# A change to a kernel

A Trainium2 kernel in raw Bass. Each change is traced through the code before it is run; then its result is given, and at the end why.

## The inputs

The reference program's inputs, by name, type and shape:

~~~text
x: float32 [128, 64, 128]
ctx_1024: float32 [128, 64, 128]
mask_1x1xSxS2_if1: int32 [1, 1, 64, 64]
mask_BxS2_if1: int32 [128, 64]
g_xattn: float32 [4]
g_ffn: float32 [4]
L0_xattn_Wq: float32 [128, 128]
L0_xattn_Wk: float32 [128, 128]
L0_xattn_Wv: float32 [128, 128]
L0_xattn_Wp: float32 [128, 128]
L0_xattn_bp: float32 [128]
L0_ffn_ln_gamma: float32 [128]
L0_ffn_ln_beta: float32 [128]
L0_ffn_router_w: float32 [8, 128]
L0_ffn_gate_up_w: float32 [8, 768, 128]
L0_ffn_down_w: float32 [8, 128, 384]
L0_ffn_shared_gate_up_w: float32 [256, 128]
L0_ffn_shared_down_w: float32 [128, 128]
L1_xattn_Wq: float32 [128, 128]
L1_xattn_bq: float32 [128]
L1_xattn_Wk: float32 [128, 128]
L1_xattn_bk: float32 [128]
L1_xattn_Wv: float32 [128, 128]
L1_xattn_bv: float32 [128]
L1_xattn_Wo: float32 [128, 128]
L1_xattn_bo: float32 [128]
L1_ffn_gate_w: float32 [8, 128]
L1_ffn_gate_b: float32 [8]
L1_ffn_rms_w: float32 [8]
L1_ffn_w1: float32 [8, 128, 256]
L1_ffn_b1: float32 [8, 256]
L1_ffn_w2: float32 [8, 256, 128]
L1_ffn_b2: float32 [8, 128]
L2_xattn_w_q: float32 [128, 128]
L2_xattn_w_k: float32 [128, 128]
L2_xattn_w_v: float32 [128, 128]
L2_xattn_w_o: float32 [128, 128]
L2_ffn_weight: float32 [128, 128]
L2_ffn_bias: float32 [128]
L3_xattn_Wq: float32 [16, 128, 8]
L3_xattn_bq: float32 [16, 8]
L3_xattn_Wk: float32 [16, 128, 8]
L3_xattn_bk: float32 [16, 8]
L3_xattn_Wv: float32 [16, 128, 8]
L3_xattn_bv: float32 [16, 8]
L3_xattn_Wo: float32 [128, 128]
L3_xattn_bo: float32 [128]
L3_ffn_router_w: float32 [8, 128]
L3_ffn_w1: float32 [8, 512, 128]
L3_ffn_b1: float32 [8, 512]
L3_ffn_w2: float32 [8, 128, 512]
L3_ffn_b2: float32 [8, 128]
~~~

## The kernel

This version passes the check below. Parts that the changes do not touch are left out, as marked.

~~~python
from contextlib import ExitStack
import numpy as np
import concourse.bass as bass
from concourse import mybir
F32 = mybir.dt.float32
F16 = mybir.dt.float16
BF16 = mybir.dt.bfloat16
F8 = mybir.dt.float8e4
I32 = mybir.dt.int32
ALU = mybir.AluOpType
ACT = mybir.ActivationFunctionType
AX = mybir.AxisListType.X
P = 128
BATCH, SEQ, D = 128, 64, 128
H, DH = 16, 8
TOK = BATCH * SEQ
TILES = TOK // P
LT = 4
CW = LT * P
CHUNKS = TILES // LT
NP = CHUNKS + 1
# ... lines 22 to 24 left out
PAIRS = H // 2
E = 8
EPS = 1e-5
NEG = 1e30
ATTN_SCALE = 1.0 / float(np.sqrt(np.float32(DH)))
GROUPS = {1: [2 * E]}
K0 = 4
# ... lines 32 to 36 left out
ATT = [0, 1, 3, 5]
FFP = {1: 2, 2: 4}
# ... lines 39 to 41 left out
SLOT = 256
NB = 2 * TOK // SLOT + E
XROWS = E * REGION + SLOT
YROWS = NB * SLOT
# ... lines 46 to 48 left out
WBUF = 3
def program(nc, a, out):
    xg = nc.dram_tensor("xg", (XROWS, D), F32, kind="Internal").ap()
    yg = nc.dram_tensor("yg", (YROWS, D), F32, kind="Internal").ap()
    with ExitStack() as ctx:
        def sb(name, shape, dt=F32):
            return ctx.enter_context(nc.sbuf_tensor(name, shape, dt))
# ... lines 56 to 58 left out
        def sem(name):
            sems[name] = ctx.enter_context(nc.semaphore(name))
            return sems[name]
# ... lines 62 to 77 left out
        ctxT = sb("ctxT", [P, 2, CW])
# ... lines 79 to 87 left out
        zeros = sb("zeros", [P, 2, D])
        gbo = sb("gbo", [P, D])
        aT = sb("aT", [P, CW])
        rden = sb("rden", [P, CW])
# ... lines 92 to 103 left out
        ve = sb("ve", [P, LT])
        rstd = sb("rstd", [P, LT])
# ... lines 106 to 113 stand in the diff
        rw = sb("rw", [P, 3, E])
        rbc = sb("rbc", [P, 4, E])
# ... lines 116 to 118 left out
        xin = sb("xin", [P, WBUF, 2, D])
        ysb = sb("ysb", [P, WBUF, 2, D])
# ... lines 121 to 145 left out
        psS = psum("psS", 1024)
        psT = psum("psT", 1024)
        psO = psum("psO", 512)
        psY = psum("psY", 512)
        psX = psum("psX", 512)
        psQ = psum("psQ", 512)
        psU = [psS[:, 0:512], psS[:, 512:1024], psT[:, 0:512], psT[:, 512:1024]]
        psG = [psO, psY]
        psB = [(psS, psO), (psT, psQ)]
        const_in, x_in, ctx_in, kexp_in = map(sem, ("const_in", "x_in", "ctx_in", "kexp_in"))
        watt_in, wffn_in, mask_in, out_done, x_rest = map(sem, ("watt_in", "wffn_in", "mask_in", "out_done", "x_rest"))
        init, setup, wq_ok, phase_done = map(sem, ("init", "setup", "wq_ok", "phase_done"))
        ln_mv, ln_eps, ln_rstd, ln_xn = map(sem, ("ln_mv", "ln_eps", "ln_rstd", "ln_xn"))
        xt_ps, xt_sb = map(sem, ("xt_ps", "xt_sb"))
# ... lines 160 to 165 stand in the diff
        for n in (1,):
            FF[n] = {k: sem(f"{k}{n}") for k in ("up_ps", "act_ok", "dn_ps", "g_done", "r_ps", "r_seq", "r_act", "r_exp")}
        MO = {}
# ... lines 169 to 179 stand in the diff
        zero_done, pad_done = map(sem, ("zero_done", "pad_done"))
        q8_ok, q16_ok, f_ps, f16_ok, fb_ok, x_f = map(sem, ("q8_ok", "q16_ok", "f_ps", "f16_ok", "fb_ok", "x_f"))
        CREDITED = [pt_ok, s_sub, t_ps, pv_ps, at_sb, y_ps, x_up, s_ps,
                    f_ps, f16_ok, fb_ok, q16_ok, x_f]
        for n in FF:
            CREDITED += [FF[n][k] for k in ("dn_ps", "g_done", "act_ok", "up_ps")]
        def val(i, u, per, plus):
            return per * u + plus if i is None else i * (2 * per) + (per * u + plus)
        def barrier(e, n):
            e.drain().then_inc(phase_done, 1)
            e.wait_ge(phase_done, 5 * (n + 1))
        def xs(i, u, t, n=1):
            if i is None:
                return x_sb[:, (u * LT + t) * D:(u * LT + t + n) * D]
            return x_sb[:, bass.ds(i * (2 * CW) + (u * LT + t) * D, n * D)]
        def v_ready(e, lay, i, u):
            if lay == 0:
                e.wait_ge(v_ok, val(i, u, 1, 1))
            else:
                e.wait_ge(q_ev, val(i, u, QUSES[lay], qbase(lay) + 2))
        def qbase(lay):
            return NP * sum(QUSES[:lay]) + (lay + 1 if lay else 0)
# ... lines 202 to 207 left out
        def _(sp):
            nconst = [0]
            def load(dst, src, s=const_in, **kw):
                sp.dma_start(dst, src, **kw).then_inc(s, 16)
                nconst[0] += s is const_in
# ... lines 213 to 219 left out
            load(b2[:, :], a["b2"])
            load(rw[:, :, :], a["rw"])
            load(rbc[:, :, :], a["rbc"].broadcast_to([P, 4, E]))
            load(bias2[:, :], a["L2_bias"].broadcast_to([P, D]))
            load(wqs[:, 0, :], a["L2_w"])
            load(tri[:, :], a["tri"])
# ... lines 226 to 232 stand in the diff
                load(w_att[:, 0:6 if lay == 0 else 4, :], a[f"watt{lay}"], watt_in)
                def load_ffn():
                    load(w_ffn[:, 0:a[f"wffn{lay}"].shape[1]], a[f"wffn{lay}"], wffn_in, max_dma_last_dim=8192)
# ... lines 236 to 241 stand in the diff
                    sp.dma_start(ctxT[:, u % 2, :], src).then_inc(ctx_in, 16)
                def spread_k(i, u):
                    b = u % 2
                    if lay == 0:
                        sp.wait_ge(kt_ok, val(i, u, 1, 1))
                    else:
                        sp.wait_ge(q_ev, val(i, u, QUSES[lay], qbase(lay) + 1))
                    for h in range(H):
                        sp.dma_start(kexp[DH * h:DH * h + DH, b, h % PAIRS, :], kT[DH * h:DH * h + DH, :]).then_inc(kexp_in, 16)
                def masks(i, u):
                    at = slice(u * LT, u * LT + LT) if i is None else bass.ds(sp.snap(i * (2 * LT) + u * LT), LT)
# ... lines 253 to 261 stand in the diff
                spread_k(None, 0)
# ... lines 263 to 281 stand in the diff
                for x in range(E):
                    row = sp.value_load(padrow[0:1, x:x + 1], min_val=0, max_val=E * REGION - SLOT)
                    sp.dma_start(xg[bass.ds(row, SLOT), :].rearrange("(t p) d -> p t d", p=P),
                                 zeros[:, :, :]).then_inc(pad_done, 16)
                sp.wait_ge(pad_done, 16 * E * (1 + lay // 3))
                sp.wait_ge(m["sc_done"], 16 * 2 * TILES)
                def rows_in(j):
                    b = j % WBUF
                    if j >= WBUF:
                        sp.wait_ge(m["t_ps"], j - WBUF + 1)
                    row = sp.value_load(table[0:1, j, 0:1], min_val=0, max_val=E * REGION)
                    sp.dma_start(xin[:, b, :, :], xg[bass.ds(row, SLOT), :].rearrange("(t p) d -> p t d", p=P))                        .then_inc(m[f"xl{b}"], 16)
                def weights_in(j):
                    b = j % WBUF
                    if j >= WBUF:
                        sp.wait_ge(m["dn_ps"], j - WBUF + 1)
                        if lay == 3:
# ... lines 299 to 317 stand in the diff
                    sp.wait_ge(MO[3]["c_ok"], u + 1)
                    sp.dma_start(out_t[:, u * LT:(u + 1) * LT, :],
                                 x_sb[:, u * CW:(u + 1) * CW].rearrange("p (t d) -> p t d", d=D)).then_inc(out_done, 16)
                sp.wait_ge(out_done, 16 * CHUNKS)
# ... lines 322 to 339 left out
        def _(pool):
            e = pool
            for s in CREDITED:
                e.sem_inc(s, K0)
# ... lines 344 to 367 left out
            def ln(ph, i, u):
                n = val(i, u, 1, ph * NP + 1)
                e.wait_ge(ln_mv, n)
                e.tensor_tensor(ve[:, :], mv[:, :, 1], eps[:, :], ALU.add).then_inc(ln_eps, 1)
                e.wait_ge(ln_eps, n)
                e.tensor_tensor(rstd[:, :], ve[:, :], mhalf[:, :], ALU.pow).then_inc(ln_rstd, 1)
# ... lines 374 to 380 left out
            def rope_k(i, u):
                rope(i, u, 0, v3(kT[:, :], 8), cosk[:, :].rearrange("p (a b) -> p a b", a=1).broadcast_to([P, 8, SEQ]),
                     sink[:, :].rearrange("p (a b) -> p a b", a=1).broadcast_to([P, 8, SEQ]), kt_ok, 0)
            def rope_v(i, u):
                rot = v3(kv_rot[:, :], 8)
                e.wait_ge(q_ev, val(i, u, 5, 4))
                e.tensor_tensor(v3(v32[:, :], 8), v3(v32[:, :], 8),
                                cosv[:, :].rearrange("p (a b) -> p a b", a=1).broadcast_to([P, 8, SEQ]), ALU.mult).then_inc(rope1, 1)
                e.tensor_tensor(rot, rot, sinv[:, :].rearrange("p (a b) -> p a b", a=1).broadcast_to([P, 8, SEQ]), ALU.mult)\
                    .then_inc(rope1, 1)
                e.wait_ge(rope1, val(i, u, 4, 4))
                if i is not None or u >= 2:
                    e.wait_ge(pv_ps, val(i, u - 1, LT, K0))
                for par in range(2):
                    rows_ = slice(64 * par, 64 * par + 64)
                    m = e.tensor_tensor(v2[rows_, u % 2, :, :].rearrange("p t (x y) -> p (t x) y", y=32)[:, :, DH * par:DH * par + DH],
                                    v3(v32[rows_, :], 64), v3(kv_rot[rows_, :], 64), ALU.add)
                m.then_inc(v_ok, 1)
            def x_bias(lay, i, u):
                if lay == 2:
                    return
                e.wait_ge(ln_xn, val(i, u, 1, ATT[lay] * NP + 1))
                e.tensor_tensor(v3(xs(i, u, 0, LT), LT), v3(xs(i, u, 0, LT), LT),
                                gbo[:, :].rearrange("p (a d) -> p a d", a=1).broadcast_to([P, LT, D]), ALU.add).then_inc(x_b, 1)
            def gather(lay, u):
                m = MO[lay]
                if u >= 2:
                    e.wait_ge(m["c_ok"], u - 1)
                for c in range(2):
                    for t in range(LT):
                        e.indirect_dma_start(
                            out=gio[:, u % 2, c * LT + t, :], out_offset=None, in_=yg,
                            in_offset=bass.IndirectOffsetOnAxis(
                                ap=posi[:, u // 2, c, (u % 2) * LT + t:(u % 2) * LT + t + 1], axis=0),
                            bounds_check=YROWS - 1).then_inc(m[f"gi{u % 2}"], 16)
            def attention(lay):
                if lay == 0:
                    rope_k(None, 0)
                if lay == 1:
                    gather(0, 0)
                    gather(0, 1)
                ln(ATT[lay], None, 0)
# ... lines 423 to 444 stand in the diff
                    e.wait_ge(zero_done, 16)
                def norm(g):
# ... lines 447 to 455 left out
                    e.tensor_tensor(mrstd[:, g % 2, :], mrstd[:, g % 2, :],
                                    mhalf[:, 0:1].broadcast_to([P, GT]), ALU.pow).then_inc(m["rstd"], 1)
# ... lines 458 to 476 left out
            def feed_forward(lay):
                ln(FFP[lay], None, 0)
                if lay == 1:
                    route1(None, 0)
                with e.Fori(0, CHUNKS // 2) as i:
                    for u in range(2):
# ... lines 483 to 492 stand in the diff
            feed_forward(1)
            barrier(e, 4)
# ... lines 495 to 497 left out
            barrier(e, 6)
            attention(3)
# ... lines 500 to 505 stand in the diff
        @block.scalar
        def _(act):
            e = act
            e.wait_ge(init, N_INIT)
            e.wait_ge(const_in, 16 * N_CONST)
            e.dma_start(xg[E * REGION:, :].rearrange("(t p) d -> p t d", p=P),
                        zeros[:, :, :]).then_inc(zero_done, 16)
            e.activation(tg[:, :], tg[:, :], ACT.Tanh).then_inc(setup, 1)
            def xt(ph, i, u):
                n = val(i, u, 1, ph * NP + 1)
                e.wait_ge(xt_ps, n)
                if i is not None or u >= 2:
                    if ph in ATT:
                        lay = ATT.index(ph)
                        e.wait_ge(q_ps, val(i, u - 1, QUSES[lay], qbase(lay)))
                    else:
                        e.wait_ge(FF[1]["up_ps"], val(i, u - 1, sum(GROUPS[1]), K0))
                e.activation(xT[:, u % 2, :], psX[:, :], ACT.Copy).then_inc(xt_sb, 1)
# ... lines 524 to 528 left out
            def k_out(lay, i, u):
                n0 = lay * NK
                if i is not None or u + n0 > 0:
                    e.wait_ge(kexp_in, val(i, u, 16 * H, 16 * H * n0))
                if i is not None or u >= 2:
                    e.wait_ge(s_ps, val(i, u - 1, LT, K0 + lay * NS))
                kw = {} if lay in (0, 2) else {"bias": vec[:, (1 if lay == 1 else 4):(2 if lay == 1 else 5)]}
                q_use(lay, i, u, 0, kT[:, :], **kw)
                if lay == 0:
                    if i is not None or u > 0:
                        e.wait_ge(v_ok, val(i, u, 1, 0))
                    q_use(lay, i, u, 1, kv_rot[:, :])
            def v_out(lay, i, u):
                if lay == 0:
                    if i is not None or u > 0:
                        e.wait_ge(v_ok, val(i, u, 1, 0))
# ... lines 545 to 549 left out
                if i is not None or u >= 2:
                    e.wait_ge(pv_ps, val(i, u - 1, LT, K0 + lay * TILES))
                for par in range(2):
                    rows_ = slice(64 * par, 64 * par + 64)
# ... lines 554 to 556 left out
            def q_out(lay, i, u):
                if i is not None or u >= 2:
                    e.wait_ge(s_ps, val(i, u - 1, LT, K0 + lay * NS))
                kw = {} if lay in (0, 2) else {"bias": vec[:, (8 if lay == 1 else 9):(9 if lay == 1 else 10)]}
                q_use(lay, i, u, QUSES[lay] - 1, qT[:, u % 2, :], scale=ATTN_SCALE, **kw)
            def exps(lay, i, u, s):
                e.wait_ge(s_sub, val(i, u, LT, K0 + lay * NS + s + 1))
                e.activation(sc[:, s % 2], sc[:, s % 2], ACT.Exp).then_inc(p_ok, 1)
            def p_high(lay, i, u, s):
# ... lines 566 to 571 stand in the diff
                if lay != 0:
                    e.activation(kv_rot[:, 0:P], ident[:, :], ACT.Identity, bias=vec[:, (2 if lay == 1 else 5):(3 if lay == 1 else 6)],
                                 scale=0.0).then_inc(bv_ok, 1)
                e.wait_ge(gb_ps, lay - lay // 3 + 1)
                e.activation(gbo[:, :], psX[:, 0:D], ACT.Copy, scale=tg[:, lay:lay + 1]).then_inc(gb_ok, 1)
            def attention(lay):
                bias_out(lay)
                k_out(lay, None, 0)
                v_out(lay, None, 0)
# ... lines 581 to 604 stand in the diff
                e.wait_ge(f["r_seq"], val(i, u, RSTEPS[1], REXP[1][0]))
                e.activation(rt[:, 4, :], rt[:, 3, :], ACT.Exp, scale=2.0 * float(np.sqrt(E))).then_inc(f["r_exp"], 1)
            def feed_forward(lay):
                if lay == 2:
                    return
                ph = FFP[lay]
                f, nb = FF[lay], sum(GROUPS[lay])
                def block_act(i, u, hb):
                    n = u * nb + hb
                    e.wait_ge(f["up_ps"], val(i, u, nb, K0 + hb + 1))
                    e.wait_ge(f["dn_ps"], val(i, u, nb, K0 + hb - 3))
                    e.activation(hbuf[:, n % 4, :], psU[n % 4], ACT.Gelu, bias=b1[:, hb:hb + 1]).then_inc(f["act_ok"], 1)
# ... lines 617 to 626 left out
            def dispatch(lay):
                m = MO[lay]
                def turned(g, c):
                    n = 2 * g + c
                    e.wait_ge(m["xt_ps"], n + 1)
                    if lay == 0:
# ... lines 633 to 635 left out
                        e.activation(xT[:, c, :], psX[:, :], ACT.Identity, bias=vec[:, 7:8], scale=vec[:, 6:7])\
                            .then_inc(m["xt_sb"], 1)
                    else:
                        if n >= 2:
                            e.wait_ge(m["r_ps"], g)
                        e.activation(xT[:, c, :], psX[:, :], ACT.Copy).then_inc(m["xt_sb"], 1)
# ... lines 642 to 661 left out
            def experts(lay):
# ... lines 663 to 673 left out
                for j in range(NB):
# ... lines 675 to 682 left out
                    else:
                        e.wait_ge(m["wl%d" % (j % WBUF)], 16 * (j // WBUF + 1))
                        if j >= 2:
                            e.wait_ge(m["dn_ps"], j - 1)
                        for k in range(n):
                            if k % 2 == 0:
                                e.wait_ge(m["up_ps"], 2 * j + k // 2 + 1)
                            act = e.activation(mh[:, b, k * SLOT:(k + 1) * SLOT], psB[b][0][:, k * SLOT:(k + 1) * SLOT],
                                               ACT.Gelu_apprx_tanh, bias=wg[:, j % WBUF, 1024 + k:1025 + k])
                        act.then_inc(m["act_ok"], 1)
# ... lines 693 to 716 left out
        def _(pe):
            e = pe
            e.wait_ge(init, N_INIT)
            e.wait_ge(const_in, 16 * N_CONST)
# ... lines 721 to 728 stand in the diff
                    m = e.transpose(psX[:, t * P:(t + 1) * P], xn[:, t, :], ident[:, :])
                m.then_inc(xt_ps, 1)
            def q_free(lay, i, u, j):
                n0 = qbase(lay) + j
# ... lines 733 to 739 stand in the diff
            def v_proj(lay, i, u):
                for j, w in enumerate((2, 5) if lay == 0 else (2,)):
                    q_free(lay, i, u, j + (2 if lay == 0 else 1))
                    for t in range(2 * LT):
                        for par in range(2):
                            m = e.matmul(psQ[64 * par:64 * par + 64, t * SEQ:(t + 1) * SEQ], ctxT[:, u % 2, t * SEQ:(t + 1) * SEQ],
                                         w_att[:, w, 64 * par:64 * par + 64], start=True, stop=True)
                    m.then_inc(q_ps, 1)
            def q_proj(lay, i, u):
                e.wait_ge(xt_sb, val(i, u, 1, ATT[lay] * NP + 1))
                q_free(lay, i, u, QUSES[lay] - 1)
                e.matmul(psQ[:, :], w_att[:, 0, :], xT[:, u % 2, :], start=True, stop=True).then_inc(q_ps, 1)
            def scores(lay, i, u, s):
                b = u % 2
                if s == 0:
                    e.wait_ge(kexp_in, val(i, u, 16 * H, 16 * H * (lay * NK + 1)))
                    e.wait_ge(q_ev, val(i, u, QUSES[lay], qbase(lay) + QUSES[lay]))
                e.wait_ge(s_sub, val(i, u, LT, K0 + lay * NS + s))
                masked = lay in (1, 2)
# ... lines 759 to 770 stand in the diff
                        m = e.matmul(psS[64 * half:64 * half + 64, 512 * k:512 * k + 512], qT[64 * k:64 * k + 64, b, c:c + SEQ],
                                     kexp[64 * k:64 * k + 64, b, :, c:c + SEQ], start=not masked, stop=True)
                m.then_inc(s_ps, 1)
            def p_turn(lay, i, u, s):
                e.wait_ge(p_ok, val(i, u, LT, lay * NS + s + 1))
                e.wait_ge(pt_ok, val(i, u, LT, lay * NT + s + K0))
                for r in range(PAIRS):
                    m = e.transpose(psT[:, r * P:(r + 1) * P], sc[:, s % 2, 2 * r:2 * r + 2, :].rearrange("p a b -> p (a b)"), ident[:, :])
                m.then_inc(t_ps, 1)
            def weigh(lay, i, u, s):
                b = u % 2
                if s == 0:
                    v_ready(e, lay, i, u)
                    e.wait_ge(at_sb, val(i, u, 1, lay * CHUNKS + K0))
                e.wait_ge(pt_ok, val(i, u, LT, lay * NT + s + 1 + K0))
# ... lines 786 to 797 left out
                m.then_inc(pv_ps, 1)
            def bias_row(lay):
# ... lines 800 to 803 left out
                    e.matmul(psX[:, 0:D], kv_rot[:, 0:P], w_att[:, 3, :], start=True, stop=False)
                e.matmul(psX[:, 0:D], ones[0:1, :], rows[0:1, lay, :], start=(lay == 0), stop=True).then_inc(gb_ps, 1)
# ... lines 806 to 812 stand in the diff
            def attention(lay):
                e.wait_ge(watt_in, 16 * (lay + 1))
                bias_row(lay)
                k_proj(lay, None, 0)
                v_proj(lay, None, 0)
# ... lines 818 to 823 stand in the diff
                def turn(i, u):
# ... lines 825 to 845 stand in the diff
                f = FF[1]
                e.wait_ge(xt_sb, val(i, u, 1, FFP[1] * NP + 1))
                if i is not None or u > 0:
# ... lines 849 to 853 left out
            def dispatch(lay):
                m = MO[lay]
                def turn_x(g, c):
# ... lines 857 to 859 left out
                    if n >= 1:
                        e.wait_ge(m["xt_sb"], n)
# ... lines 862 to 864 left out
                def route(g, c):
                    e.wait_ge(m["xt_sb"], 2 * g + c + 1)
# ... lines 867 to 965 left out
            def feed_forward(lay):
                ph = FFP[lay]
# ... lines 968 to 1041 left out
        def _(dve):
            e = dve
            e.wait_ge(init, N_INIT)
            e.wait_ge(const_in, 16 * N_CONST)
# ... lines 1046 to 1052 stand in the diff
            e.tensor_scalar(wq8[:, 0, :], w, 0.5, None, ALU.mult, saturate=False)
            e.tensor_scalar(half, w, 16.0, -16.0, ALU.min, ALU.max)
            e.tensor_tensor(big, w, w, ALU.mult).then_inc(wq_ok, 1)
            e.wait_ge(wq_ok, 2)
            e.tensor_scalar(wq8[:, 1, :], half, 1.0, None, ALU.mult, saturate=False)
# ... lines 1058 to 1060 left out
            e.tensor_copy(half, wq8[:, 1, :]).then_inc(wq_ok, 1)
            e.wait_ge(wq_ok, 5)
            e.tensor_tensor(full, full, half, ALU.subtract).then_inc(wq_ok, 1)
# ... lines 1064 to 1066 left out
            e.tensor_tensor(wq16[:, :], full, half, ALU.add).then_inc(wq_ok, 1)
            def ln(ph, i, u):
                ln_stats(i, u)
                ln_apply(ph, i, u)
            def ln_stats(i, u):
                for t in range(LT):
                    m = e.bn_stats(st[:, t, :], xs(i, u, t))
                e.drain()
                for t in range(LT):
                    m = e.bn_aggr(mv[:, t, :], st[:, t, :])
                m.then_inc(ln_mv, 1)
            def ln_apply(ph, i, u):
                n = val(i, u, 1, ph * NP + 1)
                e.wait_ge(ln_rstd, n)
                e.wait_ge(ln_mv, n)
                if i is not None or ph * NP + u > 0:
                    e.wait_ge(xt_ps, val(i, u, 1, ph * NP))
                for t in range(LT):
                    m = e.tensor_scalar(xn[:, t, :], xs(i, u, t), mv[:, t, 0:1], rstd[:, t:t + 1], ALU.subtract, ALU.mult)
                m.then_inc(ln_xn, 1)
            def over_keys(col):
                return col.rearrange("p (a b) -> p a b", b=1).broadcast_to([P, H, SEQ])
            def shift(lay, i, u, s):
                n = val(i, u, LT, lay * NS + s + 1)
                e.wait_ge(s_ps, val(i, u, LT, K0 + lay * NS + s + 1))
                e.wait_ge(t_ps, val(i, u, LT, K0 + lay * NT + s - 1))
                src = v3(psS[:, :], H)
                e.tensor_reduce(mx[:, :], src, AX, ALU.max).then_inc(s_max, 1)
# ... lines 1095 to 1102 stand in the diff
            def x_update(lay, i, u):
                e.wait_ge(y_ps, val(i, u, 1, K0 + lay * CHUNKS + 1))
                if lay != 2:
                    e.wait_ge(x_b, val(i, u, 1, (lay - lay // 3) * CHUNKS + 1))
                e.scalar_tensor_tensor(xs(i, u, 0, LT), psX[:, :], tg[:, lay:lay + 1], xs(i, u, 0, LT),
# ... lines 1108 to 1114 stand in the diff
                for c in range(2):
                    if c == 1:
                        e.drain()
                    for t in range(LT):
                        t8 = (u % 2) * LT + t
                        mm = e.scalar_tensor_tensor(xs(None, u, t), gio[:, u % 2, c * LT + t, :],
                                                    gts[:, u // 2, c, t8:t8 + 1], xs(None, u, t), ALU.mult, ALU.add)
                mm.then_inc(m["c_ok"], 1)
                if lay == 0:
                    e.wait_ge(m["c_ok"], u + 1)
            def attention(lay):
                if lay == 2:
# ... lines 1127 to 1160 stand in the diff
            def over(col):
                return col.rearrange("p (a b) -> p a b", b=1).broadcast_to([P, LT, E])
            def vec8(k):
                return rbc[:, k:k + 1, :].broadcast_to([P, LT, E])
            def logits():
                return psQ[:, 0:LT * E].rearrange("p (t x) -> p t x", t=LT)
            def dispatch(lay):
# ... lines 1168 to 1191 left out
                def pick(g):
# ... lines 1193 to 1205 left out
                    for c in range(2):
                        src = per8(2 + c)
# ... lines 1208 to 1283 left out
            def block_table(lay):
# ... lines 1285 to 1318 left out
                e.wait_ge(m["cnt_ps"], 1 + k[0])
                e.drain().then_inc(m["tab"], 1)
            def result_rows(lay):
# ... lines 1322 to 1324 left out
                e.tensor_tensor(tn[:, 0, :], tn[:, 2, :], tn[:, 1, :], ALU.subtract).then_inc(m["yrow"], 1)
                e.wait_ge(m["yrow"], 1)
                e.scalar_tensor_tensor(tn[:, 3, :], tn[:, 0, :], float(SLOT), rbc[:, 3, :], ALU.mult, ALU.subtract)                    .then_inc(m["yrow"], 1)
                e.wait_ge(m["yrow"], 2)
                e.tensor_tensor(prod, msel[:, :, :, :, :].rearrange("p g c t x -> p (g c t) x"),
                                tn[:, 3:4, :].broadcast_to([P, NG * 2 * GT, E]), ALU.mult).then_inc(m["yrow"], 1)
                e.wait_ge(m["yrow"], 3)
                e.tensor_reduce(off, prod, AX, ALU.add).then_inc(m["yrow"], 1)
                e.wait_ge(m["yrow"], 4)
                e.wait_ge(m["sc_done"], 16 * 2 * TILES)
                e.tensor_tensor(posi[:, :, :, :].rearrange("p g c t -> p (g c t)"),
                                mpos[:, :, :, :].rearrange("p g c t -> p (g c t)"), off, ALU.add).then_inc(m["yrow"], 1)
            def experts(lay):
                m, n = MO[lay], HB[lay]
                def gate(j):
                    b = j % 2
                    e.wait_ge(m["act_ok"], j + 1)
                    if j >= 2:
                        e.wait_ge(m["dn_ps"], j - 1)
                    e.tensor_tensor(mh[:, b, 2 * SLOT:3 * SLOT], psB[b][0][:, 3 * SLOT:4 * SLOT], msg[:, b, 2 * SLOT:3 * SLOT],
                                    ALU.mult)
                    e.tensor_tensor(mh[:, b, 0:2 * SLOT], psB[b][1][:, :], msg[:, b, 0:2 * SLOT], ALU.mult)\
                        .then_inc(m["h_ok"], 1)
# ... lines 1348 to 1354 stand in the diff
                    else:
                        e.wait_ge(m["wl%d" % (j % WBUF)], 16 * (j // WBUF + 1))
                        e.tensor_tensor(ysb[:, j % WBUF, :, :], y, wg[:, j % WBUF, 1028:1156].rearrange(
                            "p (a d) -> p a d", a=1).broadcast_to([P, 2, D]), ALU.add).then_inc(m["y_ok"], 1)
# ... lines 1359 to 1396 left out
            def feed_forward(lay):
                ph = FFP[lay]
# ... lines 1399 to 1467 left out
def kernel(**inputs):
    import concourse.bacc as bacc
    from concourse.bass_utils import run_bass_kernel_spmd
    def arr(name):
        return np.asarray(inputs[name])
# ... lines 1473 to 1479 left out
    partner = np.arange(D) ^ 1
    heads4 = np.arange(D).reshape(2, 4, 2, DH)
    order = heads4.transpose(2, 1, 0, 3).reshape(-1)
    back = heads4.transpose(1, 0, 2, 3).reshape(-1)
    def stack(*ms):
# ... lines 1485 to 1491 stand in the diff
        "sinv": np.concatenate([sin[:, order[:64]], sin[:, order[64:]]]),
        "gates": np.concatenate([arr("g_xattn"), arr("g_ffn")])[None, :],
        "mask_qk": arr("mask_1x1xSxS2_if1")[0, 0],
        "mask_bk": np.concatenate([arr("mask_BxS2_if1").reshape(TILES, 2, SEQ),
                                   np.ones((2 * LT, 2, SEQ), arr("mask_BxS2_if1").dtype)]).transpose(1, 0, 2)[None],
# ... lines 1497 to 1544 left out
~~~

## The check

Each version is built for the chip and then run in the instruction-level simulator with its race detector on. The run must end, and the outputs must be finite and agree with the reference within bounds. A version can fail by a data race, a semaphore race, a deadlock, NaN or inf, wrong values, a read of memory that it has not written, or a refusal by the build. The simulator fills memory that was never written with NaN and refuses most reads of bytes that still belong to an earlier tile.

## Change 1, to the kernel above

~~~diff
--- before.py
+++ after.py
@@ -106,8 +106,8 @@
         mhalf = sb("mhalf", [P, LT])
         eps = sb("eps", [P, LT])
         eps1 = sb("eps1", [P, LT])
-        m_int = sb("m_int", [P, LT, SEQ], I32)
-        negm = sb("negm", [P, 2, LT, SEQ], BF16)
+        m_int = sb("m_int", [P, 2, LT, SEQ], I32)
+        negm = sb("negm", [P, 2, 2, LT, SEQ], BF16)
         ident16 = sb("ident16", [P, P], BF16)
         b1 = sb("b1", [P, 16])
         b2 = sb("b2", [E, D])
@@ -160,6 +160,7 @@
         q_ps, q_ev, rope1, kt_ok, v_ok = map(sem, ("q_ps", "q_ev", "rope1", "kt_ok", "v_ok"))
         s_ps, s_max, s_sub, p_ok, t_ps, pt_ok, pv_ps, rd_ok, at_sb = map(
             sem, ("s_ps", "s_max", "s_sub", "p_ok", "t_ps", "pt_ok", "pv_ps", "rd_ok", "at_sb"))
+        s_go, ln_d = map(sem, ("s_go", "ln_d"))
         bv_ok, gb_ps, gb_ok, x_b, y_ps, x_up = map(sem, ("bv_ok", "gb_ps", "gb_ok", "x_b", "y_ps", "x_up"))
         m_ok = sem("m_ok")
         FF = {}
@@ -169,11 +170,12 @@
         for n in (0, 3):
             MO[n] = {k: sem(f"m_{k}{n}") for k in (
                 "mv", "ve", "rstd", "xn", "xt_ps", "xt_sb", "r_ps", "seq", "exp", "rank_ps", "sc_done",
-                "cnt_ps", "tab", "yrow", "t_ps", "t_sb", "up_ps", "act_ok", "h_ok", "dn_ps", "y_ok", "y_st",
+                "cnt_ps", "tab", "yrow", "t_ps", "t_sb", "up_ps", "act_ok", "h_ok", "dn_ps", "y_ok",
                 "g_in", "c_ok")}
             for k in range(WBUF):
                 MO[n][f"xl{k}"] = sem(f"m_xl{k}_{n}")
                 MO[n][f"wl{k}"] = sem(f"m_wl{k}_{n}")
+                MO[n][f"ys{k}"] = sem(f"m_ys{k}_{n}")
             for k in range(2):
                 MO[n][f"gi{k}"] = sem(f"m_gi{k}_{n}")
         su_ps, su_act, su_h, sd_ps, su_x = map(sem, ("su_ps", "su_act", "su_h", "sd_ps", "su_x"))
@@ -226,7 +228,7 @@
             load(tcon[:, :], a["tcon"].broadcast_to([P, 32 + NB + E * E]))
             load(tg[:, :], a["gates"].broadcast_to([P, 8]))
             for b in range(2):
-                load(m_int[b * SEQ:(b + 1) * SEQ, 0, :], a["mask_qk"])
+                load(m_int[b * SEQ:(b + 1) * SEQ, 0, 0, :], a["mask_qk"])
             assert nconst[0] == N_CONST
             sp.wait_ge(init, N_INIT)
             def attention(lay):
@@ -236,6 +238,8 @@
                 def ctx_load(i, u):
                     if i is None:
                         src = a["ctxT"][:, u * CW:(u + 1) * CW]
+                        if u >= 2:
+                            v_ready(sp, lay, i, u - 2)
                     else:
                         src = a["ctxT"][:, bass.ds(sp.snap(i * (2 * CW) + u * CW), CW)]
                         v_ready(sp, lay, i, u - 2)
@@ -253,9 +257,9 @@
                     sp.wait_ge(m_ok, val(i, u, 1, 1))
                     for b in range(2):
                         src = a["mask_bk"][:, b, at, :]
-                        sp.dma_start(m_int[b * SEQ:(b + 1) * SEQ, :, :], src.broadcast_to([SEQ, LT, SEQ])).then_inc(mask_in, 16)
+                        sp.dma_start(m_int[:, b, :, :], src.broadcast_to([P, LT, SEQ])).then_inc(mask_in, 16)
                 ctx_load(None, 0)
-                sp.wait_ge(ctx_in, 16 * (lay * (NP + 1) + 1))
+                sp.wait_ge(ctx_in, 16 * (lay * (NP + 2) + 1))
                 ctx_load(None, 1)
                 if lay == 0:
                     load(x_tiles[:, LT:, :], x_dram[:, LT:, :], x_rest)
@@ -263,19 +267,20 @@
                 if lay == 2:
                     masks(None, 0)
                     masks(None, 1)
+                ctx_load(None, 2)
                 spread_k(None, 1)
                 if lay in (0, 1):
                     load_ffn()
                 with sp.Fori(0, CHUNKS // 2) as i:
                     for u in range(2):
-                        ctx_load(i, u + 2)
+                        ctx_load(i, u + 3)
                         if lay == 2:
                             masks(i, u + 2)
                         spread_k(i, u + 2)
                 sp.wait_ge(kexp_in, 16 * H * NK * (lay + 1))
                 if lay == 2:
                     sp.wait_ge(mask_in, 32 * NK)
-                sp.wait_ge(ctx_in, 16 * (NP + 1) * (lay + 1))
+                sp.wait_ge(ctx_in, 16 * (NP + 2) * (lay + 1))
             def experts(lay):
                 m = MO[lay]
                 sp.wait_ge(m["tab"], 1)
@@ -299,19 +304,14 @@
                             sp.wait_ge(m["y_ok"], j - WBUF + 1)
                     row = sp.value_load(table[0:1, j, 1:2], min_val=0, max_val=(E - 1) * P)
                     sp.dma_start(wg[:, b, 0:WROW[lay]], a[f"wmoe{lay}"][bass.ds(row, P), :]).then_inc(m[f"wl{b}"], 16)
-                def block_out(j):
-                    sp.wait_ge(m["y_ok"], j + 1)
-                    sp.dma_start(yg[j * SLOT:(j + 1) * SLOT, :].rearrange("(t p) d -> p t d", p=P), ysb[:, j % WBUF, :, :])                        .then_inc(m["y_st"], 16)
                 for j in range(WBUF):
                     rows_in(j)
                     weights_in(j)
                 for j in range(NB):
                     if j + WBUF < NB:
                         rows_in(j + WBUF)
-                    block_out(j)
                     if j + WBUF < NB:
                         weights_in(j + WBUF)
-                sp.wait_ge(m["y_st"], 16 * NB)
             def store():
                 out_t = out.rearrange("(t p) d -> p t d", p=P)
                 for u in range(CHUNKS):
@@ -423,22 +423,32 @@
                 if lay == 0:
                     rope_v(None, 0)
                     rope_k(None, 1)
+                ln(ATT[lay], None, 1)
+                if lay == 1:
+                    gather(0, 2)
                 if lay != 2:
                     e.wait_ge(gb_ok, lay - lay // 3 + 1)
+                def turn(i, u):
+                    if lay == 0:
+                        rope_v(i, u + 1)
+                    if i is not None or u + 2 <= CHUNKS:
+                        ln(ATT[lay], i, u + 2)
+                    x_bias(lay, i, u)
+                    if lay == 0:
+                        rope_k(i, u + 2)
+                    if lay == 1 and u + 3 < CHUNKS:
+                        gather(0, u + 3)
                 if lay == 1:
                     for u in range(CHUNKS):
-                        if u + 2 < CHUNKS:
-                            gather(0, u + 2)
-                        ln(ATT[lay], None, u + 1)
-                        x_bias(lay, None, u)
+                        turn(None, u)
                     return
-                with e.Fori(0, CHUNKS // 2) as i:
-                    for u in range(2):
-                        ln(ATT[lay], i, u + 1)
-                        x_bias(lay, i, u)
-                        if lay == 0:
-                            rope_v(i, u + 1)
-                            rope_k(i, u + 2)
+                turn(None, 0)
+                turn(None, 1)
+                with e.Fori(0, (CHUNKS - 4) // 2) as i:
+                    turn(i, 2)
+                    turn(i, 3)
+                turn(None, CHUNKS - 2)
+                turn(None, CHUNKS - 1)
             def dispatch(lay):
                 m = MO[lay]
                 if lay == 0:
@@ -483,10 +493,19 @@
                         ln(FFP[lay], i, u + 1)
                         if lay == 1:
                             route1(i, u + 1)
+            def results_out(lay):
+                m = MO[lay]
+                for j in range(NB):
+                    e.wait_ge(m["y_ok"], j + 1)
+                    e.dma_start(yg[j * SLOT:(j + 1) * SLOT, :].rearrange("(t p) d -> p t d", p=P), ysb[:, j % WBUF, :, :])\
+                        .then_inc(m[f"ys{j % WBUF}"], 16)
+                for b in range(WBUF):
+                    e.wait_ge(m[f"ys{b}"], 16 * (NB // WBUF))
             attention(0)
             barrier(e, 0)
             dispatch(0)
             barrier(e, 1)
+            results_out(0)
             barrier(e, 2)
             attention(1)
             barrier(e, 3)
@@ -500,6 +519,7 @@
             barrier(e, 7)
             dispatch(3)
             barrier(e, 8)
+            results_out(3)
             barrier(e, 9)
             for u in range(CHUNKS):
                 gather(3, u)
@@ -566,6 +586,12 @@
                 e.wait_ge(t_ps, val(i, u, LT, K0 + lay * NT + s + 1))
                 e.wait_ge(pv_ps, val(i, u, LT, K0 + lay * TILES + s - 1))
                 e.activation(pT[:, s % 2, :], psT[:, :], ACT.Copy).then_inc(pt_ok, 1)
+            def inverse(lay, i, u):
+                e.wait_ge(pv_ps, val(i, u, LT, K0 + lay * TILES + LT))
+                e.wait_ge(at_sb, val(i, u, 1, K0 + lay * CHUNKS))
+                e.activation(rden[:, :], psY[:, :], ACT.Ln).then_inc(ln_d, 1)
+                e.wait_ge(ln_d, val(i, u, 1, lay * CHUNKS + 1))
+                e.activation(rden[:, :], rden[:, :], ACT.Exp, scale=-1.0).then_inc(rd_ok, 1)
             def bias_out(lay):
                 if lay == 2:
                     return
@@ -581,24 +607,29 @@
                 xt(ATT[lay], None, 0)
                 q_out(lay, None, 0)
                 k_out(lay, None, 1)
+                xt(ATT[lay], None, 1)
                 exps(lay, None, 0, 0)
                 exps(lay, None, 0, 1)
                 p_high(lay, None, 0, 0)
                 def turn(i, u):
                     for s in range(LT):
+                        if s == 1:
+                            q_out(lay, i, u + 1)
+                        if s == 3 and (i is not None or u + 2 <= CHUNKS):
+                            xt(ATT[lay], i, u + 2)
                         p_high(lay, i, *ahead(u, s, 1))
                         exps(lay, i, *ahead(u, s, 2))
                         if s == 0:
                             v_out(lay, i, u + 1)
-                            xt(ATT[lay], i, u + 1)
-                        if s == 1:
-                            q_out(lay, i, u + 1)
-                        if s == 3:
+                        if s == 2:
                             k_out(lay, i, u + 2)
+                    inverse(lay, i, u)
                 turn(None, 0)
-                with e.Fori(0, (CHUNKS - 2) // 2) as i:
-                    turn(i, 1)
+                turn(None, 1)
+                with e.Fori(0, (CHUNKS - 4) // 2) as i:
                     turn(i, 2)
+                    turn(i, 3)
+                turn(None, CHUNKS - 2)
                 turn(None, CHUNKS - 1)
             def route_exp(i, u):
                 f = FF[1]
@@ -721,8 +752,10 @@
             def ln_t(ph, i, u):
                 n = val(i, u, 1, ph * NP + 1)
                 e.wait_ge(ln_xn, n)
-                if ph in ATT and (i is not None or u > 1):
-                    e.wait_ge(x_up, val(i, u - 2, 1, K0 + ATT.index(ph) * CHUNKS + 1))
+                if ph in ATT and (i is not None or u >= 4):
+                    e.wait_ge(x_up, val(i, u - 4, 1, K0 + ATT.index(ph) * CHUNKS + 1))
+                if ph in ATT and i is None and u in (1, 2, 3):
+                    e.wait_ge(xt_sb, ph * NP + u)
                 if ph not in ATT and (i is not None or u > 0):
                     e.wait_ge(xt_sb, val(i, u, 1, ph * NP))
                 for t in range(LT):
@@ -733,7 +766,7 @@
                 if i is not None or QUSES[lay] * u + n0 > 0:
                     e.wait_ge(q_ev, val(i, u, QUSES[lay], n0))
             def k_proj(lay, i, u):
-                e.wait_ge(ctx_in, val(i, u, 16, 16 * (lay * (NP + 1) + 1)))
+                e.wait_ge(ctx_in, val(i, u, 16, 16 * (lay * (NP + 2) + 1)))
                 for j, w in enumerate((1, 4) if lay == 0 else (1,)):
                     q_free(lay, i, u, j)
                     e.matmul(psQ[:, :], w_att[:, w, :], ctxT[:, u % 2, :], start=True, stop=True).then_inc(q_ps, 1)
@@ -759,12 +792,14 @@
                 if masked:
                     if s == 0:
                         e.wait_ge(m_ok, 1 if lay == 1 else val(i, u, 1, 2))
-                    m = negm[:, 0, 0:1, :] if lay == 1 else negm[:, b, s:s + 1, :]
-                    for k in range(2):
-                        for half in range(2):
-                            e.matmul(psS[64 * half:64 * half + 64, 512 * k:512 * k + 512],
-                                     ident16[:, 64 * half:64 * half + 64], m.broadcast_to([P, H // 2, SEQ]),
-                                     start=True, stop=False)
+                e.sem_inc(s_go, 1)
+                if masked:
+                    for half in range(2):
+                        for k in range(2):
+                            rows_ = slice(64 * k, 64 * k + 64)
+                            m = negm[rows_, 0, 0, 0:1, :] if lay == 1 else negm[rows_, b, half, s:s + 1, :]
+                            e.matmul(psS[64 * half:64 * half + 64, 512 * k:512 * k + 512], ident16[rows_, rows_],
+                                     m.broadcast_to([64, PAIRS, SEQ]), start=True, stop=False)
                 for half in range(2):
                     for k in range(2):
                         c = s * P + half * SEQ
@@ -806,7 +841,10 @@
                 e.wait_ge(gb_ok, lay - lay // 3 + 1)
             def out_proj(lay, i, u):
                 e.wait_ge(at_sb, val(i, u, 1, lay * CHUNKS + 1 + K0))
-                e.wait_ge(xt_sb, val(i, u + 1, 1, ATT[lay] * NP + 1))
+                if i is not None or u + 3 <= CHUNKS:
+                    e.wait_ge(xt_sb, val(i, u + 3, 1, ATT[lay] * NP + 1))
+                elif u >= 1:
+                    e.wait_ge(x_up, val(i, u, 1, lay * CHUNKS + K0))
                 for t in range(LT):
                     m = e.matmul(psX[:, t * D:(t + 1) * D], aT[:, t * P:(t + 1) * P], w_att[:, 3, :], start=True, stop=True)
                 m.then_inc(y_ps, 1)
@@ -818,6 +856,7 @@
                 ln_t(ATT[lay], None, 0)
                 q_proj(lay, None, 0)
                 k_proj(lay, None, 1)
+                ln_t(ATT[lay], None, 1)
                 scores(lay, None, 0, 0)
                 scores(lay, None, 0, 1)
                 p_turn(lay, None, 0, 0)
@@ -825,21 +864,23 @@
                     for s in range(LT):
                         scores(lay, i, *ahead(u, s, 2))
                         if s == 1:
-                            ln_t(ATT[lay], i, u + 1)
+                            q_proj(lay, i, u + 1)
+                        if s == 3 and (i is not None or u + 2 <= CHUNKS):
+                            ln_t(ATT[lay], i, u + 2)
                         p_turn(lay, i, *ahead(u, s, 1))
                         weigh(lay, i, u, s)
                         if s == 0:
-                            if u > 0:
-                                out_proj(lay, i, u - 1)
                             v_proj(lay, i, u + 1)
-                        if s == 1:
-                            q_proj(lay, i, u + 1)
-                        if s == 3:
+                        if s == 2:
                             k_proj(lay, i, u + 2)
+                        if s == 3 and (i is not None or u > 0):
+                            out_proj(lay, i, u - 1)
                 turn(None, 0)
-                with e.Fori(0, (CHUNKS - 2) // 2) as i:
-                    turn(i, 1)
+                turn(None, 1)
+                with e.Fori(0, (CHUNKS - 4) // 2) as i:
                     turn(i, 2)
+                    turn(i, 3)
+                turn(None, CHUNKS - 2)
                 turn(None, CHUNKS - 1)
                 out_proj(lay, None, CHUNKS - 1)
             def router(i, u):
@@ -1046,7 +1087,7 @@
             e.wait_ge(x_in, 16)
             e.tensor_copy(ident16[:, :], ident[:, :])
             e.tensor_copy(tri16[:, :], tri[:, :])
-            e.tensor_scalar(negm[:, 0, 0, :], m_int[:, 0, :], 0.0, -NEG, ALU.is_equal, ALU.mult).then_inc(m_ok, 1)
+            e.tensor_scalar(negm[:, 0, 0, 0, :], m_int[:, 0, 0, :], 0.0, -NEG, ALU.is_equal, ALU.mult).then_inc(m_ok, 1)
             w, big, half, full = (wqs[:, k, :] for k in range(4))
             e.tensor_scalar(w, w, 448.0, -448.0, ALU.min, ALU.max).then_inc(wq_ok, 1)
             e.wait_ge(wq_ok, 1)
@@ -1095,8 +1136,6 @@
                 e.wait_ge(s_max, n)
                 e.tensor_tensor(sc[:, s % 2], src, over_keys(mx[:, :]), ALU.subtract).then_inc(s_sub, 1)
             def normalise(lay, i, u):
-                e.wait_ge(pv_ps, val(i, u, LT, K0 + lay * TILES + LT))
-                e.reciprocal(rden[:, :], psY[:, :]).then_inc(rd_ok, 1)
                 e.wait_ge(rd_ok, val(i, u, 1, lay * CHUNKS + 1))
                 e.wait_ge(y_ps, val(i, u, 1, K0 + lay * CHUNKS))
                 e.tensor_tensor(aT[:, :], psO[:, :], rden[:, :], ALU.mult).then_inc(at_sb, 1)
@@ -1108,7 +1147,7 @@
                                        ALU.mult, ALU.add).then_inc(x_up, 1)
             def masks(i, u):
                 e.wait_ge(mask_in, val(i, u, 32, 32))
-                e.tensor_scalar(negm[:, u % 2], m_int[:, :, :], 0.0, -NEG, ALU.is_equal, ALU.mult).then_inc(m_ok, 1)
+                e.tensor_scalar(negm[:, u % 2], m_int[:, :, :, :], 0.0, -NEG, ALU.is_equal, ALU.mult).then_inc(m_ok, 1)
             def combine(lay, u):
                 m = MO[lay]
                 e.wait_ge(m[f"gi{u % 2}"], 16 * 2 * LT * (u // 2 + 1))
@@ -1127,34 +1166,41 @@
                     masks(None, 0)
                 if lay == 1:
                     combine(0, 0)
+                    combine(0, 1)
                 ln(ATT[lay], None, 0)
+                if lay == 0:
+                    e.wait_ge(x_rest, 16)
+                ln(ATT[lay], None, 1)
                 for s in range(2):
                     shift(lay, None, 0, s)
-                if lay == 0:
-                    e.wait_ge(x_rest, 16)
                 def turn(i, u):
-                    if lay == 2:
-                        masks(i, u + 1)
-                    if lay == 1 and u + 1 < CHUNKS:
-                        combine(0, u + 1)
-                    ln_stats(i, u + 1)
+                    more = i is not None or u + 2 <= CHUNKS
                     for s in range(LT):
                         shift(lay, i, *ahead(u, s, 2))
                         if s == 0:
-                            ln_apply(ATT[lay], i, u + 1)
-                            if u > 0:
-                                x_update(lay, i, u - 1)
-                        if s == 3:
-                            normalise(lay, i, u)
+                            if i is not None or u >= 2:
+                                x_update(lay, i, u - 2)
+                            if lay == 2:
+                                masks(i, u + 1)
+                        if s == 1 and more:
+                            if lay == 1 and u + 2 < CHUNKS:
+                                combine(0, u + 2)
+                            ln_stats(i, u + 2)
+                        if s == 2 and more:
+                            ln_apply(ATT[lay], i, u + 2)
+                    normalise(lay, i, u)
                 if lay == 1:
                     for u in range(CHUNKS):
                         turn(None, u)
                 else:
                     turn(None, 0)
-                    with e.Fori(0, (CHUNKS - 2) // 2) as i:
-                        turn(i, 1)
+                    turn(None, 1)
+                    with e.Fori(0, (CHUNKS - 4) // 2) as i:
                         turn(i, 2)
+                        turn(i, 3)
+                    turn(None, CHUNKS - 2)
                     turn(None, CHUNKS - 1)
+                x_update(lay, None, CHUNKS - 2)
                 x_update(lay, None, CHUNKS - 1)
             def r4(k):
                 return rt[:, k, :].rearrange("p (t x) -> p t x", t=LT)
@@ -1348,7 +1394,7 @@
                 def result(j):
                     e.wait_ge(m["dn_ps"], j + 1)
                     if j >= WBUF:
-                        e.wait_ge(m["y_st"], 16 * (j - WBUF + 1))
+                        e.wait_ge(m[f"ys{j % WBUF}"], 16 * (j // WBUF))
                     y = psY[:, 0:2 * D].rearrange("p (t d) -> p t d", t=2)
                     if lay == 0:
                         e.tensor_copy(ysb[:, j % WBUF, :, :], y).then_inc(m["y_ok"], 1)
@@ -1485,7 +1531,7 @@
         return np.stack(ms, axis=1)
     arrays = {
         "x": arr("x").reshape(TOK, D),
-        "ctxT": np.concatenate([arr("ctx_1024").reshape(TOK, D).T, np.zeros((D, 2 * CW), f32)], axis=1),
+        "ctxT": np.concatenate([arr("ctx_1024").reshape(TOK, D).T, np.zeros((D, 3 * CW), f32)], axis=1),
         "ident": np.eye(P, dtype=f32),
         "cosk": cos.T, "sink": sin.T,
         "cosv": np.concatenate([cos[:, order[:64]], cos[:, order[64:]]]),
~~~

### Trace

1. Hunks in order.
- m_int gains a batch axis [P,2,LT,SEQ]. negm becomes [P,2,2,LT,SEQ], about 2 KiB more per partition in all.
- Semaphores: s_go and ln_d added, y_st replaced by ys0..ys2.
- SP: mask loads use 128 partitions. ctx_load runs one chunk further ahead (NP+2 = 19 loads). block_out is removed.
- Pool: new `turn` with ln two chunks ahead and gather three ahead; results_out(0) and results_out(3) issue the yg stores.
- ScalarE: `inverse` (Ln, then Exp) on psY and rden; xt moves to u+2.
- PE: ln_t and out_proj waits on psX, scores with 64-row mask matmuls, new turn order.
- DVE: reciprocal gone, masks/combine/ln/x_update moved, result waits on ys.
- Host: ctxT padded by 3*CW.

2. Trip counts. CHUNKS = 16, NP = 17, NB = 72. Every new loop is turn 0, turn 1, then i = 0..5 with u = 2,3 (chunks 2..13), then 14 and 15. ln covers 0, 1 and turns 0..14, so 2..16: 17 in all, equal to NP, which keeps the `ph * NP` bases. DVE, Pool, PE and ScalarE skip together at turn 15 (`u + 2 <= CHUNKS`). x_update covers 0..13 in turns 2..15, then 14 and 15.

3. Is ctxT in bounds and counted? SP loads 0, 1, 2, then i*2+3 and i*2+4 for i = 0..7, so up to 18: 19 chunks, and the array has 16+3. k_proj waits 16*(19*lay + c + 1), up to c = 17. ctx_load(c) waits for V of c-2, and K of c-2 was projected earlier on PE. The slot c%2 is free.

4. Can loads share ctx_in in flight? Formerly ctx_load(c) followed spread_k(c-1), whose kt_ok or q_ev meant k_proj(c-1) had waited for load c-1. Now ctx_load(None,2) precedes spread_k(None,1) and waits only for V of chunk 0. That does not imply load 1 landed, since k_proj(1) comes after v_proj(0) and q_proj(0). So k_proj(1)'s wait for 32 could mix completions of loads 1 and 2. The Trainium skill warns that two DMAs in flight on one semaphore can satisfy a wait early on silicon, and that issue order is not completion order. This is a real hardware hazard.

5. Does the check object? The passing kernel shows the same shape on the same queue. block_out(j) had `.then_inc(m["y_st"], 16)` on SP, and result(j) waited `16 * (j - WBUF + 1)`. With j = 5 it waits 48 while store 4 may also be in flight, because the `y_ok` waits order the issues, not the completions. No printed line separates them, yet that version passes. All ctx_in increments likewise come from SP. The old explicit wait between loads 0 and 1 is evidence the other way. This stays open as the main risk.

6. psX. The PE order is ln_t 0, 1, 2 (turn 0), 3, out 0 (turn 1), 4, out 1 (turn 2), and so on. ln_t(1..3) wait `xt_sb, ph * NP + u`, so the previous transpose was copied out. ln_t(4) waits x_up for chunk 0, the out_proj just before it. out_proj(v) waits xt_sb for v+3. In turn 14, out_proj(13) waits xt_sb(16). In turn 15, out_proj(14) waits x_up 14+K0, meaning x_update(13). The last, out_proj(15), waits for x_update(14). Each user of the bank is closed by its predecessor's reader.

7. Cycle? DVE turn u, s = 0 runs x_update(u-2), needing out_proj(u-2) from PE turn u-1, which needs ScalarE xt(u+1) in turn u-1 and normalise(u-2). ln_apply(u+2) needs Pool ln(u+2), behind rope_v(u+1). That needs v_out(u+1), which ScalarE runs after exps(u,2), and shift(u,2) has already gone by on DVE. ln_apply also needs xt_ps of chunk u+1, from PE turn u-1. PE ln_t(u+2) at s = 3 follows scores(u+1,1), whose s_sub comes from shift(u+1,0) before ln_apply. No loop.

8. Prologue. DVE ln(1) now precedes shift(0,0). Pool ln(1) follows rope_v(0) and rope_k(1), which need k_proj(1) and k_out(1), hence spread_k(0). None needs shift. `e.wait_ge(x_rest, 16)` stands before ln(1) reads chunk 1. In layer 1, gather(2) waits c_ok 1, and combine(0) precedes ln on DVE.

9. inverse. ScalarE waits for all four pv_ps of chunk u, and `at_sb` >= K0 + 16*lay + u, so normalise(u-1) has read rden. Exp waits ln_d, which makes the same-engine read safe. DVE waits rd_ok before using rden. PE weigh(u+1,0) waits at_sb of normalise(u), which follows rd_ok, so psY is not overwritten early. Denominators are sums of exponentials after max subtraction, so they are positive and Ln is finite. exp(-ln d) is 1/d within table error.

10. aT. normalise(u) waits y_ps for out_proj(u-1), which PE issues at the end of turn u after weigh(u,3). DVE reaches normalise after shift(u+1,1), whose scores came at the start of PE s = 3. Closed.

11. ln buffers. ln_stats(u+2) follows ln_apply(u+1) on DVE, with a drain before bn_aggr rewrites mv. Pool rewrites rstd only after the new ln_mv. ln_apply(c) waits for transposes through c-1 before rewriting xn. x_bias(u) waits ln_xn(u), and x_update waits x_b.

12. xT and psQ. xt(c) waits q_ps through chunk c-2. The psQ order stays V(u+1), Q(u+1), K(u+2) on PE and ScalarE alike.

13. Masks. `ident16[rows_, rows_]` is a 64x64 identity at partitions 64k; the moving operand is [64,8,64], 512 columns into bank k. Row tile k stays with bank k, as in the kexp matmuls, avoiding two row tiles on one bank. Layer 1 reads negm[:,0,0,0,:], written at setup, with mask_qk in both halves. Layer 2 reads the `half` plane, equal on all partitions, so each query row gets its batch's mask. DVE masks(u+1) overwrites the slot of u-1 after shift(u,2), past scores(u-1,3). SP masks(17) waits m_ok 18 = 1 + 17.

14. Gathers. gather(c) waits c_ok c-1, so combine(c-2) has freed slot c%2. combine(c) waits gi{c%2} at 128*(c//2+1), and gather(u+3) in turn u follows combine(u+1) from DVE turn u-1. Sound.

15. results_out. Pool stores j after y_ok j+1, and result(3) waits ys0 >= 16, store 0. The last waits are 16*24 = 384, and 72/3 = 24. ys slots carry one store in flight each. Barriers 2 and 9 follow before gathers read yg.

16. s_go is incremented by PE alone and no printed line waits on it, so it orders nothing and blocks nothing.

17. Weighing. Buffers, banks, counts and cycles close. The riskiest access is k_proj reading ctxT after ctx_load(2) goes out beside load 1. Slot reuse itself is closed by `v_ready(sp, lay, i, u - 2)`, but the wait value rests on same-queue completions, which the passing y_st pattern suggests the check accepts. The forecast is a pass; a semaphore race on ctx_in is the alternative.

Verdict before the run: it passes the check (chance of passing: 62 in 100).

### Result

The version failed with a semaphore race.

~~~text
SemaphoreRace: SP (I-95) increments semaphore 102:ctx_in from 32 to 48 and is not ordered after PE (I-10727)'s wait for it >= 32, which can be met by SP (I-75) (incremented it to 32) and also by this update: on hardware the wait may pass after either.
~~~

## Trying a fix

Step 4 found it: ctx_load(None, 2) is SP (I-95), 32 to 48; ctx_load(None, 1) is I-75; k_proj(1) on PE (I-10727) waits for 32. The loop's ctx_load(i, u + 3) repeats the slip. Each load from chunk 2 on must follow its predecessor's full count.

~~~diff
--- before.py
+++ after.py
@@ -244,4 +244,6 @@
                         src = a["ctxT"][:, bass.ds(sp.snap(i * (2 * CW) + u * CW), CW)]
                         v_ready(sp, lay, i, u - 2)
+                    if i is not None or u > 1:
+                        sp.wait_ge(ctx_in, val(i, u, 16, 16 * lay * (NP + 2)))
                     sp.dma_start(ctxT[:, u % 2, :], src).then_inc(ctx_in, 16)
                 def spread_k(i, u):
~~~

Load c now waits for 16 * (lay * (NP + 2) + c), exactly the loads before it, so its increment is ordered after those that k_proj(c - 1) counted. The wait needs only DMAs already issued, so it adds no cycle, and the 19 loads keep their count. The remaining risk is a second fault behind this one, in the reordered psX uses, the new mask matmuls or the yg stores on Pool; the printed waits there appear to close. Chance of passing: 80 in 100.

The patched version failed with a data race.

~~~text
RaceCondition: Serialization hazard (Pool instruction with Q7 core 0 reading SBUF partitions 64-79 then Pool instruction with Q7 core 4 reading SBUF partitions 64-79): the earlier instruction is Pool instruction #40 and engine Pool is only synchronized with Pool instructions through #38 when the current instruction issues; two Q7 cores both reading, or both writing, the same 16 SBUF partitions at the same time can corrupt data and hang the Pool engine (seen on trn2 hardware). Make the Pool engine wait for the earlier instruction's completion before it issues the current one.
Earlier instruction:
I-5307 :  PL TensorTensor out=[dt.float32@v2_set+264200:[[4096, 64], [32, 64], [1, 8]]] in=[dt.float32@v32_set+32768:[[512, 64], [1, 512]], dt.float32@kv_rot_set+32768:[[512, 64], [1, 512]]] op=AluOpType.add  update:S[v_ok]++1
Current instruction:
[cut]
~~~

### A second try, on top of the first

The run shows the first fault gone; this one stood behind it. Pool instruction #40 is the par = 1 add of rope_v, on partitions 64 to 127, so core 0 reads 64-79. Its v2_set offset is 264200 = 64 * 4096 + 2048 + 8, the slot u % 2 = 1, which fits rope_v(None, 1) in turn(None, 0). The current instruction is cut; by the code it is likely the add in ln(ATT[lay], i, u + 2), where core 4 reads 64-79. Before the change rope_k followed rope_v, and k_out waits v_ok before the q_ev that likely admits it. The new order puts ln there, whose ln_mv wait says nothing of v_ok. A wait on v_ok at the end of rope_v covers every caller, prologue and loop, and keeps the new order.

~~~diff
--- before.py
+++ after.py
@@ -399,4 +399,5 @@
                                     v3(v32[rows_, :], 64), v3(kv_rot[rows_, :], 64), ALU.add)
                 m.then_inc(v_ok, 1)
+                e.wait_ge(v_ok, val(i, u, 1, 1))
             def x_bias(lay, i, u):
                 if lay == 2:
~~~

The wait is for u + 1 rope_v completions, the same value that v_ready uses, and Pool alone raises v_ok, so it ends once #40 completes and cannot close a cycle. Every later Pool instruction then follows the half-partition add. The par = 0 add keeps cores 0 to 3 on partitions 0 to 63, as in a full instruction. What remains is a third fault in later phases, such as the mask matmuls or results_out, which no run has shown clean. Chance of passing: 80 in 100.

The patched version passed the check.

The pass confirms both patches together on this check; the patched version was not run on a chip. The first cause's "must follow its predecessor's full count" is too strong: an increment ordered after the wait itself would also do. That `q_ev` admits `rope_k` was a guess at left-out lines. Both faults are cured. Given up are overlap between ctx loads, and between `rope_v`'s last add and the next Pool instruction. No hunk was tested alone.

## Why change 1 failed

An increment that a wait did not count is safe when ordered after that wait or after the increments it counted. Before the change, the `kt_ok` wait in `spread_k` gave the first order in layer 0; that `kt_ok` follows `k_proj` rests partly on the left-out lines of `rope`. The Trainium skill's DMA page says engines finish independently, so a second DMA can fill the count. PE could read a stale part of `ctxT` slot 1; the window needs a late load 1.

The trace in hindsight. Step 4 named the exact pair and called it a real hardware hazard. Step 5 then set it aside because "that version passes" with `y_st`. The printed lines show nothing that orders store 3 after `result(5)`'s wait for 48 or after the landing of store 2, and why that was accepted is not shown. One unexplained acceptance cannot license another pair. This change also replaces `y_st` by one semaphore per slot.

Better evidence was at hand: `sp.wait_ge(ctx_in, 16 * (lay * (NP + 2) + 1))` kept between loads 0 and 1, and the old `spread_k` order that step 4 itself described.

Step 4 also stopped at the first pair and did not follow it into the loop. Step 17 repeats step 5's inference.

Step 7 saw `ln(u+2)` behind `rope_v(u+1)` but asked only whether the waits formed a cycle. It did not ask which Q7 core serves partitions 64 to 127 in a half-partition add and in the full-width one after it. The patched version needed a wait there too.

To carry over. When a prefetch is moved one trip earlier, take each wait for a count on a shared semaphore: it is safe if every DMA it does not count is issued only after that wait has passed or after the DMAs it counts have landed. A similar pattern that a check once accepted does not supply that order. When Pool instructions are reordered, check also that one starting at another partition has completed before a later one, from a different core, reads partitions that it reads or writes partitions that it writes.
